# A change to a kernel

A Trainium2 kernel in raw Bass. Each change is traced through the code before it is run; then its result is given, and at the end why.

## The inputs

From the reference program:

~~~python
kernel_name = 'mk_flamingo_gated_d1_seqx_r8_b3ad37'
~~~

The reference program's inputs, by name, type and shape:

~~~text
x: float32 [4, 256, 256]
ctx_1024: float32 [4, 256, 128]
g_xattn: float32 [1]
g_ffn: float32 [1]
L0_xattn_in_proj_w: float32 [256, 128]
L0_xattn_conv_w: float32 [256, 4]
L0_xattn_conv_b: float32 [256]
L0_xattn_x_proj_w: float32 [40, 256]
L0_xattn_dt_proj_w: float32 [256, 8]
L0_xattn_dt_proj_b: float32 [256]
L0_xattn_A_log: float32 [256, 16]
L0_xattn_D: float32 [256]
L0_ffn_gate_w: float32 [8, 256]
L0_ffn_shared_wg: float32 [352, 256]
L0_ffn_shared_wu: float32 [352, 256]
L0_ffn_shared_wd: float32 [256, 352]
L0_ffn_exp_wg: float32 [8, 176, 256]
L0_ffn_exp_wu: float32 [8, 176, 256]
L0_ffn_exp_wd: float32 [8, 256, 176]
~~~

## The kernel

This version passes the check below.

~~~python
from contextlib import ExitStack
import numpy as np
import concourse.bass as bass
from concourse import mybir
F32 = mybir.dt.float32
BF16 = mybir.dt.bfloat16
U32 = mybir.dt.uint32
ALU = mybir.AluOpType
ACT = mybir.ActivationFunctionType
P = 128
B, L, D = 4, 256, 256
DM, DI, DS, DC, DR = 128, 256, 16, 4, 8
EH = DI // P
LH = L // P
KT = D // P
NE, FF = 8, 176
NU = NE + 2
FCAT = NU * FF
FB = (FCAT + P - 1) // P
LASTF = FCAT - (FB - 1) * P
SCALE = 2.5
EPS = 1e-5
PC_CONVW = 0
PC_CONVB = PC_CONVW + EH * DC
PC_DTB = PC_CONVB + EH
PC_D = PC_DTB + EH
PC_ALOG = PC_D + EH
PC_GX = PC_ALOG + EH * DS
PC_GF = PC_GX + 1
PC_IOTA = PC_GF + 1
NPC = PC_IOTA + NE
XROWS = 3 * 2 * DS
XM = XROWS + DR
DA_RING, DBU_RING, PROD_RING, HT_RING = 2, 3, 3, 3
UNITS = B * LH * NU
GROUPS = [(0, 4), (4, 8), (8, 12), (12, FB)]
NG = len(GROUPS)
def group_last_unit(g):
    return (min(GROUPS[g][1] * P, FCAT) - 1) // FF
def schedule():
    order = [("load", 0)]
    order += [(t, 0) for t in ("project", "conv", "silu_u", "xproj", "split", "dt", "delta", "first")]
    order.append(("spread_b", 0))
    steps = B * DS
    before = {6: (["project"], ["conv"]), 7: ([], ["silu_u"]), 8: (["xproj"], ["split"]), 9: (["dt"], []),
              10: ([], ["delta"])}
    behind = {1: ([], ["gate_y"]), 2: (["to_tokens"], ["residual"]), 3: ([], ["norm"]), 4: (["to_features"], []),
              5: (["logits"], ["route"])}
    z = {0: ["z_stats"], 12: ["z_norm"], 14: ["z_gate"]}
    unit_at = {}
    for u in range(UNITS):
        b, j = divmod(u, LH * NU)
        unit_at.setdefault(DS * (b + 1) + 5 + j * DS // (LH * NU), []).append(u)
    for s in range(DS * (B + 1) + 5 + DS):
        b, n = divmod(s, DS)
        units = unit_at.get(s, [])
        if units:
            order.append(("up", units[0]))
        if 1 <= s <= steps:
            order.append(("spread_c", s - 1))
        if units:
            order.append(("gate", units[0]))
        fill, follow = [], []
        if b + 1 < B and n in before:
            fill += [(t, b + 1) for t in before[n][0]]
            follow += [(t, b + 1) for t in before[n][1]]
        if 1 <= b <= B and n in behind:
            fill += [(t, b - 1) for t in behind[n][0]]
            follow += [(t, b - 1) for t in behind[n][1]]
        if b < B and n in z:
            follow += [(t, b) for t in z[n]]
        if s < steps:
            order.append(("scan", s))
        if s % 2 == 0 and s + 2 < DS:
            order.append(("spread_b", s // 2 + 1))
        order += fill
        if units:
            order.append(("mul", units[0]))
        order += follow
        if 1 <= s <= steps:
            order.append(("prod", s - 1))
        for u in units[1:]:
            order += [("up", u), ("gate", u), ("mul", u)]
    return order + [("flush", UNITS)]
def mixer(nc, ctxT, x, params, w_in, w_x, w_dt, w_gate, w_up, w_down, ident_in, sel_in, out):
    order = schedule()
    with ExitStack() as stack:
        def sb(name, shape, dt=F32):
            return stack.enter_context(nc.sbuf_tensor(name, shape, dt))
        def ps(name, shape, dt=F32):
            return stack.enter_context(nc.psum_tensor(name, shape, dt))
        def sem(name):
            return stack.enter_context(nc.semaphore(name))
        ctx_sb = sb("ctx_sb", [P, B, L])
        x_sb = sb("x_sb", [P, B, LH, D])
        par = sb("par", [P, NPC])
        win = sb("win", [P, DI])
        wx = sb("wx", [P, EH, XM])
        wdt = sb("wdt", [P, DI])
        wg = sb("wg", [P, KT, NE])
        wup = sb("wup", [P, KT, NU, 2 * FF])
        wdn = sb("wdn", [P, FB, D])
        ident = sb("ident", [P, P])
        sel = sb("sel", [P, 2 * DS, P], BF16)
        cwh = sb("cwh", [P, EH * DC + EH])
        aneg = sb("aneg", [P, EH * DS])
        aexp = sb("aexp", [P, EH * DS])
        gtanh = sb("gtanh", [P, 2])
        gates = sb("gates", [P, 2])
        minus_half = sb("minus_half", [P, B * LH])
        zst = sb("zst", [P, B * LH, 6])
        zmv = sb("zmv", [P, B * LH, 2])
        zve = sb("zve", [P, B * LH])
        zrs = sb("zrs", [P, B * LH])
        zn = sb("zn", [P, LH, L])
        zt = sb("zt", [P, LH, L])
        sz = sb("sz", [P, 2, LH, L])
        xh = sb("xh", [P, 2, EH, L])
        tu = sb("tu", [P, EH, L])
        u = sb("u", [P, 2, EH, L])
        xraw = sb("xraw", [P, EH, L])
        xdbl = sb("xdbl", [P, L])
        parts = sb("parts", [XROWS, 2, L], BF16)
        rest1 = sb("rest1", [2 * 2 * DS, L])
        rest2 = sb("rest2", [2 * DS, L])
        dabs = sb("dabs", [P, EH, L])
        dexp = sb("dexp", [P, EH, L])
        dln = sb("dln", [P, EH, L])
        drel = sb("drel", [P, EH, L])
        dy = sb("dy", [P, EH, L])
        dnc = sb("dnc", [P, EH, L])
        dsum = sb("dsum", [P, EH, L])
        delta = sb("delta", [P, 2, EH, L])
        du = sb("du", [P, 2, EH, L])
        uD = sb("uD", [P, 2, EH, L])
        bb = sb("bb", [P, 2, DS, L])
        dbu = sb("dbu", [P, DBU_RING, EH, L])
        hs = sb("hs", [P, 2, EH, L])
        prod = sb("prod", [P, PROD_RING, EH, L])
        acc = sb("acc", [P, 2, EH, L])
        ysum = sb("ysum", [P, EH, L])
        yg = sb("yg", [P, EH, L])
        x2 = x_sb
        st2 = sb("st2", [P, LH, 6])
        mv2 = sb("mv2", [P, LH, 2])
        ve2 = sb("ve2", [P, LH])
        rs2 = sb("rs2", [P, LH])
        hn = sb("hn", [P, LH, D])
        hnT = sb("hnT", [P, 2, KT, L])
        rex = sb("rex", [P, LH * NE])
        rs1 = sb("rs1", [P, LH * NE])
        score = sb("score", [P, LH * NE])
        top = sb("top", [P, LH, 8])
        topi = sb("topi", [P, LH, 8], U32)
        topf = sb("topf", [P, LH, 2])
        den = sb("den", [P, LH])
        rden = sb("rden", [P, LH])
        topw = sb("topw", [P, LH, 2])
        pick = sb("pick", [P, LH, 2, NE])
        wtok = sb("wtok", [P, 2, LH, NE])
        tg = sb("tg", [P, 2, FF])
        ag = sb("ag", [P, 2, FF])
        hcat = sb("hcat", [P, 2, FCAT])
        hT = sb("hT", [P, HT_RING, 4 * P])
        outb = sb("outb", [P, 2, D])
        brows = nc.dram_tensor("brows", (B, DS, L), F32).ap()
        psA = ps("psA", [P, DA_RING, EH, L])
        psC = ps("psC", [P, 2, 512])
        psM = ps("psM", [P, 512])
        psU = ps("psU", [P, 2, 512])
        psD = ps("psD", [P, 2, D])
        d_par, d_ctx0, d_ctx, d_win, d_wx = sem("d_par"), sem("d_ctx0"), sem("d_ctx"), sem("d_win"), sem("d_wx")
        d_wdt, d_id, d_sel, d_x0, d_x = sem("d_wdt"), sem("d_id"), sem("d_sel"), sem("d_x0"), sem("d_x")
        d_wg, d_wup, d_wdn = sem("d_wg"), sem("d_wup"), sem("d_wdn")
        d_brow, d_bb = sem("d_brow"), sem("d_bb")
        d_out = [sem("d_out0"), sem("d_out1")]
        s_half, s_aexp, s_aneg, s_gt, s_gates = sem("s_half"), sem("s_aexp"), sem("s_aneg"), sem("s_gt"), sem("s_gates")
        s_mh, s_zero = sem("s_mh"), sem("s_zero")
        s_zst, s_zmv, s_zve, s_zrs, s_zn, s_zt, s_sz = (sem("s_zst"), sem("s_zmv"), sem("s_zve"), sem("s_zrs"),
                                                       sem("s_zn"), sem("s_zt"), sem("s_sz"))
        s_xin, s_xh, s_tap, s_tu, s_u = sem("s_xin"), sem("s_xh"), sem("s_tap"), sem("s_tu"), sem("s_u")
        s_xdbl, s_xd, s_hi, s_rest, s_parts = sem("s_xdbl"), sem("s_xd"), sem("s_hi"), sem("s_rest"), sem("s_parts")
        s_dtp, s_soft, s_del, s_delta, s_du, s_uD = (sem("s_dtp"), sem("s_soft"), sem("s_del"), sem("s_delta"),
                                                    sem("s_du"), sem("s_uD"))
        s_bps, s_bb, s_cps, s_dA, s_dbu = sem("s_bps"), sem("s_bb"), sem("s_cps"), sem("s_dA"), sem("s_dbu")
        s_scan, s_prod, s_add, s_nsum = sem("s_scan"), sem("s_prod"), sem("s_add"), sem("s_nsum")
        s_ys, s_yg, s_yT, s_x2, s_st2, s_mv2, s_ve2, s_rs2 = (sem("s_ys"), sem("s_yg"), sem("s_yT"), sem("s_x2"),
                                                             sem("s_st2"), sem("s_mv2"), sem("s_ve2"), sem("s_rs2"))
        s_hn, s_hT2, s_hnT, s_log, s_rex, s_rt, s_w = (sem("s_hn"), sem("s_hT2"), sem("s_hnT"), sem("s_log"),
                                                       sem("s_rex"), sem("s_rt"), sem("s_w"))
        s_up, s_tanh, s_ag, s_mul, s_tr, s_ht, s_dn, s_fin = (sem("s_up"), sem("s_tanh"), sem("s_ag"), sem("s_mul"),
                                                             sem("s_tr"), sem("s_ht"), sem("s_dn"), sem("s_fin"))
        s_chain = sem("s_chain")
        Wh = cwh[:, 0:EH * DC].rearrange("p (h k) -> p h k", h=EH)
        def wide(ap, n):
            return ap.unsqueeze(1).broadcast_to([ap.shape[0], n, ap.shape[1]])
        def on_pe(m):
            return m < DS and m % 2 == 1
        def added(m):
            if on_pe(m):
                return s_nsum, m // 2 + 1
            return s_add, (m // 2 + 1 if m < DS else m - DS // 2 + 1)
        def groups_after(unit, lag):
            u0 = unit - lag
            if u0 < 0 or u0 >= UNITS:
                return []
            t, j = divmod(u0, NU)
            return [NG * t + g for g in range(NG) if group_last_unit(g) == j]
        block = stack.enter_context(nc.Block())
        @block.sync
        def _(sp):
            sp.dma_start(ctx_sb[:, 0, :], ctxT[:, 0, :]).then_inc(d_ctx0, 16)
            sp.dma_start(wx[:, :, :], w_x).then_inc(d_wx, 16)
            sp.dma_start(sel[0:XROWS, :, :], sel_in).then_inc(d_sel, 16)
            sp.dma_start(x_sb[:, 0], x[0].rearrange("(h p) d -> p h d", p=P)).then_inc(d_x0, 16)
            sp.dma_start(ctx_sb[:, 1:B, :], ctxT[:, 1:B, :]).then_inc(d_ctx, 16)
            for b in range(1, B):
                sp.dma_start(x_sb[:, b], x[b].rearrange("(h p) d -> p h d", p=P)).then_inc(d_x, 16)
            sp.dma_start(wg[:, :, :], w_gate).then_inc(d_wg, 16)
            for k in range(KT):
                sp.dma_start(wup[:, k], w_up[:, k]).then_inc(d_wup, 16)
            sp.dma_start(wdn[:, 0:FB - 1, :], w_down[0:(FB - 1) * P].rearrange("(f p) d -> p f d", p=P)).then_inc(d_wdn, 16)
            sp.dma_start(wdn[0:LASTF, FB - 1, :], w_down[(FB - 1) * P:FCAT]).then_inc(d_wdn, 16)
            for task, i in order:
                if task == "xproj" and i >= 1:
                    sp.wait_ge(s_xd, i + 1)
                    sp.dma_start(brows[i], xdbl[0:DS, :]).then_inc(d_brow, 16)
                elif task == "split" and i >= 1:
                    sp.wait_ge(d_brow, 16 * i)
                    if i >= 2:
                        sp.wait_ge(s_dbu, DS * (i - 1))
                    sp.dma_start(bb[:, i % 2], brows[i].unsqueeze(0).broadcast_to([P, DS, L])).then_inc(d_bb, 16)
                elif task in ("gate", "flush"):
                    for unit in ([i] if task == "gate" else range(UNITS, UNITS + 4)):
                        for g in groups_after(unit, 4):
                            t, q = divmod(g, NG)
                            if q == NG - 1:
                                b, h = divmod(t, LH)
                                sp.wait_ge(s_fin, t + 1)
                                sp.dma_start(out[b, h * P:(h + 1) * P, :], outb[:, t % 2, :]).then_inc(d_out[t % 2], 16)
            for q in d_out:
                sp.wait_ge(q, 16 * B * LH // 2)
        @block.tensor
        def _(pe):
            psM_read = []
            def take_misc(reader, value):
                if psM_read:
                    pe.wait_ge(*psM_read.pop())
                psM_read.append((reader, value))
            def spread_b(k):
                b = 2 * k // DS
                take_misc(s_bb, k + 1)
                pe.wait_ge(s_parts, b + 1)
                for i in range(2):
                    last = pe.matmul(psM[:, i * L:(i + 1) * L], sel[0:XROWS, (2 * k + i) % DS, :], parts[:, b % 2, :],
                                     start=True, stop=True)
                last.then_inc(s_bps, 1)
            for task, i in order:
                if task == "project":
                    take_misc(s_xh, (EH + 1) * (i + 1))
                    if i == 0:
                        pe.wait_ge(d_ctx0, 16)
                        pe.wait_ge(d_win, 16)
                    if i == 1:
                        pe.wait_ge(d_ctx, 16)
                    for h in range(EH):
                        last = pe.matmul(psM[:, h * L:(h + 1) * L], win[:, h * P:(h + 1) * P], ctx_sb[:, i, :],
                                         start=True, stop=True)
                    last.then_inc(s_xin, 1)
                elif task == "xproj":
                    take_misc(s_xd, i + 1)
                    if i == 0:
                        pe.wait_ge(d_wx, 16)
                    pe.wait_ge(s_u, i + 1)
                    for h in range(EH):
                        last = pe.matmul(psM[0:XM, 0:L], wx[:, h, :], u[:, i % 2, h, :], start=(h == 0), stop=(h == EH - 1))
                    last.then_inc(s_xdbl, 1)
                elif task == "dt":
                    take_misc(s_soft, 6 * i + 4)
                    if i == 0:
                        pe.wait_ge(d_wdt, 16)
                    pe.wait_ge(s_xd, i + 1)
                    for h in range(EH):
                        last = pe.matmul(psM[:, h * L:(h + 1) * L], wdt[XROWS:XM, h * P:(h + 1) * P],
                                         xdbl[XROWS:XM, :], start=True, stop=True)
                    last.then_inc(s_dtp, 1)
                elif task == "spread_b":
                    if i == 0:
                        pe.wait_ge(d_sel, 16)
                    spread_b(i)
                elif task == "spread_c":
                    b, n = divmod(i, DS)
                    if i == 0:
                        pe.wait_ge(d_sel, 16)
                    if i % DS == 0:
                        pe.wait_ge(s_parts, b + 1)
                    if i >= 2:
                        pe.wait_ge(s_prod, i - 1)
                    pe.matmul(psC[:, i % 2, 0:L], sel[0:XROWS, DS + n, :], parts[:, b % 2, :],
                              start=True, stop=True).then_inc(s_cps, 1)
                elif task == "prod" and on_pe(i):
                    if i == 1:
                        pe.wait_ge(d_id, 16)
                    pe.wait_ge(s_prod, i + 1)
                    pe.matmul(psD[:, :, :], ident[:, :], prod[:, i % PROD_RING], start=(i == 1),
                              stop=(i == DS - 1)).then_inc(s_nsum, 1)
                elif task == "to_tokens":
                    take_misc(s_x2, i + 1)
                    pe.wait_ge(s_yg, i + 1)
                    for lh in range(LH):
                        for h in range(EH):
                            last = pe.transpose(psM[:, lh * D + h * P:lh * D + (h + 1) * P],
                                                yg[:, h, lh * P:(lh + 1) * P], ident[:, :])
                    last.then_inc(s_yT, 1)
                elif task == "to_features":
                    take_misc(s_hnT, i + 1)
                    pe.wait_ge(s_hn, LH * (i + 1))
                    for k in range(KT):
                        for lh in range(LH):
                            last = pe.transpose(psM[:, k * L + lh * P:k * L + (lh + 1) * P],
                                                hn[:, lh, k * P:(k + 1) * P], ident[:, :])
                    last.then_inc(s_hT2, 1)
                elif task == "logits":
                    take_misc(s_rex, i + 1)
                    if i == 0:
                        pe.wait_ge(d_wg, 16)
                    pe.wait_ge(s_hnT, i + 1)
                    for lh in range(LH):
                        for k in range(KT):
                            last = pe.matmul(psM[:, lh * NE:(lh + 1) * NE], hnT[:, i % 2, k, lh * P:(lh + 1) * P],
                                             wg[:, k, :], start=(k == 0), stop=(k == KT - 1))
                    last.then_inc(s_log, 1)
                if task in ("up", "flush"):
                    for unit in ([i] if task == "up" else range(UNITS, UNITS + 4)):
                        if unit < UNITS:
                            t, j = divmod(unit, NU)
                            b, lh = divmod(t, LH)
                            if unit == 0:
                                pe.wait_ge(d_wup, 16 * KT)
                            pe.wait_ge(s_hnT, b + 1)
                            if unit >= 2:
                                pe.wait_ge(s_mul, unit - 1)
                            for k in range(KT):
                                last = pe.matmul(psU[:, unit % 2, 0:2 * FF], hnT[:, b % 2, k, lh * P:(lh + 1) * P],
                                                 wup[:, k, j, :], start=(k == 0), stop=(k == KT - 1))
                            last.then_inc(s_up, 1)
                        for g in groups_after(unit, 2):
                            t, q = divmod(g, NG)
                            take_misc(s_ht, g + 1)
                            pe.wait_ge(s_mul, unit - 1)
                            for f in range(*GROUPS[q]):
                                m = P if f < FB - 1 else LASTF
                                c = (f - GROUPS[q][0]) * P
                                last = pe.transpose(psM[0:m, c:c + P], hcat[:, t % 2, f * P:f * P + m], ident[:, :])
                            last.then_inc(s_tr, 1)
                        for g in groups_after(unit, 3):
                            t, q = divmod(g, NG)
                            if g == 0:
                                pe.wait_ge(d_wdn, 32)
                            if q == 0 and t >= 1:
                                pe.wait_ge(s_fin, t)
                            if q == 0 and t == 0:
                                pe.wait_ge(s_ys, 1)
                            pe.wait_ge(s_ht, g + 1)
                            for f in range(*GROUPS[q]):
                                m = P if f < FB - 1 else LASTF
                                c = (f - GROUPS[q][0]) * P
                                last = pe.matmul(psD[:, 0, :], hT[0:m, g % HT_RING, c:c + P], wdn[0:m, f, :],
                                                 start=(f == 0), stop=(f == FB - 1))
                            last.then_inc(s_dn, 1)
        @block.scalar
        def _(act):
            act.dma_start(par[:, :], params).then_inc(d_par, 16)
            act.dma_start(win[:, :], w_in).then_inc(d_win, 16)
            act.dma_start(wdt[XROWS:XM, :], w_dt).then_inc(d_wdt, 16)
            act.dma_start(ident[:, :], ident_in).then_inc(d_id, 16)
            def exps(m):
                b, n = divmod(m, DS)
                if n == 0:
                    act.wait_ge(s_delta, b + 1)
                if m == 0:
                    act.wait_ge(s_aneg, 1)
                    act.wait_ge(s_zero, 1)
                if m >= DA_RING:
                    act.wait_ge(s_scan, m - DA_RING + 1)
                for h in range(EH):
                    last = act.activation(psA[:, m % DA_RING, h, 1:L], delta[:, b % 2, h, 1:L], ACT.Exp,
                                          scale=aneg[:, h * DS + n:h * DS + n + 1])
                last.then_inc(s_dA, 1)
            def copy_b(k):
                act.wait_ge(s_bps, k + 1)
                act.copy(bb[:, 0, 2 * k:2 * k + 2, :].rearrange("p s l -> p (s l)"), psM[:, :]).then_inc(s_bb, 1)
            for task, i in order:
                if task == "load":
                    act.wait_ge(d_par, 16)
                    act.activation(gtanh[:, :], par[:, PC_GX:PC_GX + 2], ACT.Tanh).then_inc(s_gt, 1)
                    act.activation(aexp[:, :], par[:, PC_ALOG:PC_ALOG + EH * DS], ACT.Exp).then_inc(s_aexp, 1)
                elif task == "project":
                    act.wait_ge(s_xin, i + 1)
                    if i == 0:
                        act.wait_ge(s_half, 1)
                    if i >= 2:
                        act.wait_ge(s_u, i - 1)
                    for h in range(EH):
                        act.activation(xh[:, i % 2, h, :], psM[:, h * L:(h + 1) * L], ACT.Identity,
                                       scale=Wh[:, h, DC - 1:DC],
                                       bias=cwh[:, EH * DC + h:EH * DC + h + 1]).then_inc(s_xh, 1)
                    if i >= 1:
                        act.wait_ge(s_tap, EH * (DC - 1) * i)
                    act.copy(xraw[:, :, :].rearrange("p h l -> p (h l)"), psM[:, :]).then_inc(s_xh, 1)
                elif task == "silu_u":
                    act.wait_ge(s_tap, EH * (DC - 1) * (i + 1))
                    if i >= 1:
                        act.wait_ge(s_u, i)
                    act.activation(tu[:, :, :], xh[:, i % 2], ACT.Tanh).then_inc(s_tu, 1)
                elif task == "xproj":
                    act.wait_ge(s_xdbl, i + 1)
                    if i >= 1:
                        act.wait_ge(s_dtp, i)
                        act.wait_ge(s_rest, i)
                    if i >= 2:
                        act.wait_ge(d_brow, 16 * (i - 1))
                    act.copy(xdbl[0:XM, :], psM[0:XM, 0:L]).then_inc(s_xd, 1)
                    if i >= 2:
                        act.wait_ge(s_cps, DS * (i - 1))
                    if i == 2:
                        act.wait_ge(s_bps, DS // 2)
                    act.wait_ge(s_xd, i + 1)
                    act.copy(parts[:, i % 2, :], xdbl[0:XROWS, :]).then_inc(s_hi, 1)
                elif task == "dt":
                    act.preload_act_table_set("natural_log_exp_and_others")
                    act.wait_ge(s_dtp, i + 1)
                    if i >= 1:
                        act.wait_ge(s_delta, i)
                    for h in range(EH):
                        act.activation(dabs[:, h, :], psM[:, h * L:(h + 1) * L], ACT.Abs,
                                       bias=par[:, PC_DTB + h:PC_DTB + h + 1]).then_inc(s_soft, 1)
                    for h in range(EH):
                        last = act.activation(drel[:, h, :], psM[:, h * L:(h + 1) * L], ACT.Relu,
                                              bias=par[:, PC_DTB + h:PC_DTB + h + 1])
                        last.then_inc(s_soft, 1)
                    act.wait_ge(s_soft, 6 * i + 2)
                    act.activation(dexp[:, :, :], dabs[:, :, :], ACT.Exp, scale=-1.0).then_inc(s_soft, 1)
                    act.wait_ge(s_soft, 6 * i + 5)
                    act.activation(dln[:, :, :], dexp[:, :, :], ACT.Ln, bias=1.0).then_inc(s_soft, 1)
                    if i >= 2:
                        act.wait_ge(*added(DS * (i - 2)))
                    for h in range(EH):
                        act.activation(uD[:, i % 2, h, :], u[:, i % 2, h, :], ACT.Copy,
                                       scale=par[:, PC_D + h:PC_D + h + 1]).then_inc(s_uD, 1)
                elif task == "spread_b":
                    copy_b(i)
                elif task == "first":
                    exps(0)
                elif task == "scan":
                    if i + 1 < B * DS:
                        exps(i + 1)
                elif task == "z_gate":
                    act.wait_ge(s_zn, LH * (i + 1))
                    if i >= 1:
                        act.wait_ge(s_sz, i)
                    act.activation(zt[:, :, :], zn[:, :, :], ACT.Tanh, scale=0.5).then_inc(s_zt, 1)
                elif task == "to_features":
                    act.wait_ge(s_hT2, i + 1)
                    if i >= 2:
                        act.wait_ge(s_up, LH * NU * (i - 1))
                    act.copy(hnT[:, i % 2, :, :].rearrange("p k l -> p (k l)"), psM[:, :]).then_inc(s_hnT, 1)
                elif task == "logits":
                    act.wait_ge(s_log, i + 1)
                    if i >= 1:
                        act.wait_ge(s_w, i)
                    act.activation(rex[:, :], psM[:, 0:LH * NE], ACT.Exp, scale=-1.0).then_inc(s_rex, 1)
                if task in ("up", "flush"):
                    for unit in ([i] if task == "up" else range(UNITS, UNITS + 4)):
                        if unit < UNITS:
                            act.wait_ge(s_up, unit + 1)
                            if unit >= 2:
                                act.wait_ge(s_ag, unit - 1)
                            act.activation(tg[:, unit % 2, :], psU[:, unit % 2, 0:FF], ACT.Tanh,
                                           scale=0.5).then_inc(s_tanh, 1)
                        for g in groups_after(unit, 2):
                            q = g % NG
                            act.wait_ge(s_tr, g + 1)
                            if g >= HT_RING:
                                act.wait_ge(s_dn, g - HT_RING + 1)
                            full = sum(1 for f in range(*GROUPS[q]) if f < FB - 1) * P
                            last = act.copy(hT[:, g % HT_RING, 0:full], psM[:, 0:full])
                            if q == NG - 1:
                                last = act.copy(hT[0:LASTF, g % HT_RING, full:full + P], psM[0:LASTF, full:full + P])
                            last.then_inc(s_ht, 1)
        @block.vector
        def _(dve):
            links = [0]
            def link(ins):
                links[0] += 1
                ins.then_inc(s_chain, 1)
                dve.wait_ge(s_chain, links[0])
            def mul(unit):
                t, j = divmod(unit, NU)
                b, lh = divmod(t, LH)
                if j == 0 and t >= 2:
                    dve.wait_ge(s_tr, NG * (t - 1))
                dve.wait_ge(s_ag, unit + 1)
                dst = hcat[:, t % 2, j * FF:(j + 1) * FF]
                up = psU[:, unit % 2, FF:2 * FF]
                if j < 2:
                    last = dve.tensor_tensor(dst, ag[:, unit % 2, :], up, ALU.mult)
                else:
                    if j == 2:
                        dve.wait_ge(s_w, b + 1)
                    last = dve.scalar_tensor_tensor(dst, up, wtok[:, b % 2, lh, j - 2:j - 1], ag[:, unit % 2, :],
                                                    ALU.mult, ALU.mult)
                last.then_inc(s_mul, 1)
            for task, i in order:
                if task == "load":
                    dve.memset(psA[:, :, :, 0:1], 0.0).then_inc(s_zero, 1)
                    dve.memset(minus_half[:, :], -0.5).then_inc(s_mh, 1)
                    dve.wait_ge(d_par, 16)
                    dve.tensor_scalar(cwh[:, :], par[:, PC_CONVW:PC_DTB], 0.5, None, ALU.mult).then_inc(s_half, 1)
                    dve.wait_ge(s_gt, 1)
                    dve.tensor_scalar(gates[:, :], gtanh[:, :], 0.5, None, ALU.mult).then_inc(s_gates, 1)
                    dve.wait_ge(s_aexp, 1)
                    dve.tensor_scalar(aneg[:, :], aexp[:, :], -1.0, None, ALU.mult).then_inc(s_aneg, 1)
                elif task == "conv":
                    dve.wait_ge(s_xh, (EH + 1) * (i + 1))
                    if i == 0:
                        dve.wait_ge(s_half, 1)
                    for k in range(DC - 1):
                        back = DC - 1 - k
                        for h in range(EH):
                            done = EH * ((DC - 1) * i + k) + h
                            if k >= 1:
                                dve.wait_ge(s_tap, done - 1)
                            dve.scalar_tensor_tensor(xh[:, i % 2, h, back:L], xraw[:, h, 0:L - back],
                                                     Wh[:, h, k:k + 1], xh[:, i % 2, h, back:L],
                                                     ALU.mult, ALU.add).then_inc(s_tap, 1)
                elif task == "silu_u":
                    dve.wait_ge(s_tu, i + 1)
                    if i >= 2:
                        dve.wait_ge(s_uD, EH * (i - 1))
                    dve.scalar_tensor_tensor(u[:, i % 2], tu[:, :, :], 1.0, xh[:, i % 2], ALU.add,
                                             ALU.mult).then_inc(s_u, 1)
                elif task == "split":
                    dve.wait_ge(s_hi, i + 1)
                    m1, m2 = 2 * 2 * DS, 2 * DS
                    dve.tensor_tensor(rest1[:, :], xdbl[0:m1, :], parts[0:m1, i % 2, :], ALU.subtract).then_inc(s_rest, 1)
                    dve.wait_ge(s_rest, i + 1)
                    link(dve.tensor_copy(parts[0:m1, i % 2, :], rest1[:, :]))
                    link(dve.tensor_tensor(rest2[:, :], rest1[0:m2, :], parts[0:m2, i % 2, :], ALU.subtract))
                    dve.tensor_copy(parts[0:m2, i % 2, :], rest2[:, :]).then_inc(s_parts, 1)
                elif task == "delta":
                    dve.wait_ge(s_soft, 6 * i + 5)
                    link(dve.tensor_scalar(dy[:, :, :], dexp[:, :, :], 1.0, None, ALU.add))
                    link(dve.scalar_tensor_tensor(dnc[:, :, :], dy[:, :, :], -1.0, dexp[:, :, :], ALU.add, ALU.subtract))
                    link(dve.tensor_tensor(dsum[:, :, :], drel[:, :, :], dnc[:, :, :], ALU.subtract))
                    dve.wait_ge(s_soft, 6 * i + 6)
                    if i >= 2:
                        dve.wait_ge(s_dA, DS * (i - 1))
                        dve.wait_ge(s_dbu, DS * (i - 1))
                    dve.tensor_tensor(delta[:, i % 2], dln[:, :, :], dsum[:, :, :], ALU.add).then_inc(s_delta, 1)
                    dve.wait_ge(s_delta, i + 1)
                    dve.tensor_tensor(du[:, i % 2], delta[:, i % 2], u[:, i % 2], ALU.mult).then_inc(s_du, 1)
                elif task == "scan":
                    dve.wait_ge(s_dA, i + 1)
                    dve.wait_ge(s_dbu, i + 1)
                    if i >= 2:
                        dve.wait_ge(s_prod, i - 1)
                    flat = "p h l -> p (h l)"
                    dve.tensor_tensor_scan(hs[:, i % 2].rearrange(flat), psA[:, i % DA_RING].rearrange(flat),
                                           dbu[:, i % DBU_RING].rearrange(flat), 0.0, ALU.mult, ALU.add).then_inc(s_scan, 1)
                elif task == "prod":
                    dve.wait_ge(s_scan, i + 1)
                    dve.wait_ge(s_cps, i + 1)
                    if i >= PROD_RING:
                        dve.wait_ge(*added(i - PROD_RING))
                    dve.tensor_tensor(prod[:, i % PROD_RING], hs[:, i % 2], wide(psC[:, i % 2, 0:L], EH),
                                      ALU.mult).then_inc(s_prod, 1)
                elif task == "z_stats":
                    if i == 0:
                        dve.wait_ge(d_x0, 16)
                    if i == 1:
                        dve.wait_ge(d_x, 16 * (B - 1))
                    for h in range(LH):
                        dve.bn_stats(zst[:, i * LH + h, :], x_sb[:, i, h, :]).then_inc(s_zst, 1)
                    dve.wait_ge(s_zst, LH * (i + 1))
                    for h in range(LH):
                        dve.bn_aggr(zmv[:, i * LH + h, :], zst[:, i * LH + h, :]).then_inc(s_zmv, 1)
                elif task == "z_norm":
                    dve.wait_ge(s_zrs, i + 1)
                    dve.wait_ge(s_zmv, LH * (i + 1))
                    if i >= 1:
                        dve.wait_ge(s_zt, i)
                    for h in range(LH):
                        c = i * LH + h
                        dve.tensor_scalar(zn[:, h, :], x_sb[:, i, h, :], zmv[:, c, 0:1], zrs[:, c:c + 1],
                                          ALU.subtract, ALU.mult).then_inc(s_zn, 1)
                elif task == "z_gate":
                    dve.wait_ge(s_zt, i + 1)
                    dve.scalar_tensor_tensor(sz[:, i % 2], zt[:, :, :], 1.0, zn[:, :, :], ALU.add,
                                             ALU.mult).then_inc(s_sz, 1)
                elif task == "gate_y":
                    dve.wait_ge(s_sz, i + 1)
                    if i >= 1:
                        dve.wait_ge(s_yT, i)
                    if i == 0:
                        dve.wait_ge(s_nsum, DS // 2)
                        dve.wait_ge(*added(DS - 2))
                        dve.tensor_tensor(ysum[:, :, :], psD[:, :, :], acc[:, 0], ALU.add).then_inc(s_ys, 1)
                        dve.wait_ge(s_ys, 1)
                        y = ysum[:, :, :]
                    else:
                        dve.wait_ge(*added(DS * (i + 1) - 1))
                        y = acc[:, i % 2]
                    dve.tensor_tensor(yg[:, :, :], y, sz[:, i % 2], ALU.mult).then_inc(s_yg, 1)
                elif task == "residual":
                    dve.wait_ge(s_yT, i + 1)
                    if i == 0:
                        dve.wait_ge(s_gates, 1)
                    dve.scalar_tensor_tensor(x2[:, i].rearrange("p h d -> p (h d)"), psM[:, :], gates[:, 0:1],
                                             x_sb[:, i].rearrange("p h d -> p (h d)"), ALU.mult, ALU.add).then_inc(s_x2, 1)
                    dve.wait_ge(s_x2, i + 1)
                    for h in range(LH):
                        dve.bn_stats(st2[:, h, :], x2[:, i, h, :]).then_inc(s_st2, 1)
                    dve.wait_ge(s_st2, LH * (i + 1))
                    if i >= 1:
                        dve.wait_ge(s_rs2, i)
                    for h in range(LH):
                        dve.bn_aggr(mv2[:, h, :], st2[:, h, :]).then_inc(s_mv2, 1)
                elif task == "norm":
                    dve.wait_ge(s_rs2, i + 1)
                    dve.wait_ge(s_mv2, LH * (i + 1))
                    if i >= 1:
                        dve.wait_ge(s_hT2, i)
                    for h in range(LH):
                        dve.tensor_scalar(hn[:, h, :], x2[:, i, h, :], mv2[:, h, 0:1], rs2[:, h:h + 1],
                                          ALU.subtract, ALU.mult).then_inc(s_hn, 1)
                elif task == "route":
                    dve.wait_ge(s_rex, i + 1)
                    link(dve.tensor_scalar(rs1[:, :], rex[:, :], 1.0, None, ALU.add))
                    link(dve.reciprocal(score[:, :], rs1[:, :]))
                    for h in range(LH):
                        last = dve.max(top[:, h, :], score[:, h * NE:(h + 1) * NE])
                    link(last)
                    for h in range(LH):
                        last = dve.max_index(topi[:, h, :], top[:, h, :], score[:, h * NE:(h + 1) * NE])
                    link(last)
                    dve.tensor_copy(topf[:, :, :], topi[:, :, 0:2])
                    link(dve.scalar_tensor_tensor(den[:, :], top[:, :, 0], 1e-20, top[:, :, 1], ALU.add, ALU.add))
                    link(dve.reciprocal(rden[:, :], den[:, :]))
                    link(dve.scalar_tensor_tensor(topw[:, :, :], top[:, :, 0:2], SCALE,
                                                  rden[:, :].unsqueeze(2).broadcast_to([P, LH, 2]), ALU.mult, ALU.mult))
                    for h in range(LH):
                        for r in range(2):
                            last = dve.tensor_scalar(pick[:, h, r, :], par[:, PC_IOTA:PC_IOTA + NE], topf[:, h, r:r + 1],
                                                     topw[:, h, r:r + 1], ALU.is_equal, ALU.mult)
                    link(last)
                    dve.tensor_tensor(wtok[:, i % 2], pick[:, :, 0, :], pick[:, :, 1, :], ALU.add).then_inc(s_w, 1)
                elif task == "mul":
                    mul(i)
                if task in ("gate", "flush"):
                    for unit in ([i] if task == "gate" else range(UNITS, UNITS + 4)):
                        if unit < UNITS:
                            dve.wait_ge(s_tanh, unit + 1)
                            dve.scalar_tensor_tensor(ag[:, unit % 2, :], tg[:, unit % 2, :], 1.0,
                                                     psU[:, unit % 2, 0:FF], ALU.add, ALU.mult).then_inc(s_ag, 1)
                        for g in groups_after(unit, 4):
                            t, q = divmod(g, NG)
                            if q == NG - 1:
                                b, lh = divmod(t, LH)
                                dve.wait_ge(s_dn, g + 1)
                                if t >= 2:
                                    dve.wait_ge(d_out[t % 2], 16 * (t // 2))
                                dve.scalar_tensor_tensor(outb[:, t % 2, :], psD[:, 0, :], gates[:, 1:2],
                                                         x2[:, b, lh, :], ALU.mult, ALU.add).then_inc(s_fin, 1)
        @block.gpsimd
        def _(pool):
            def times_b(m):
                b, n = divmod(m, DS)
                if n == 0:
                    pool.wait_ge(s_du, b + 1)
                if b == 0 and n % 2 == 0:
                    pool.wait_ge(s_bb, n // 2 + 1)
                if b >= 1 and n == 0:
                    pool.wait_ge(d_bb, 16 * b)
                if m >= DBU_RING:
                    pool.wait_ge(s_scan, m - DBU_RING + 1)
                pool.tensor_tensor(dbu[:, m % DBU_RING], du[:, b % 2], wide(bb[:, b % 2, n, :], EH),
                                   ALU.mult).then_inc(s_dbu, 1)
            for task, i in order:
                if task == "spread_b" and i == 0:
                    times_b(0)
                elif task == "scan":
                    if i + 1 < B * DS:
                        times_b(i + 1)
                elif task == "prod" and not on_pe(i):
                    b, n = divmod(i, DS)
                    pool.wait_ge(s_prod, i + 1)
                    if n == 0:
                        pool.wait_ge(s_uD, EH * (b + 1))
                        if b >= 2:
                            pool.wait_ge(s_yg, b - 1)
                        before = uD[:, b % 2]
                    else:
                        pool.wait_ge(*added(i - 2 if b == 0 else i - 1))
                        before = acc[:, b % 2]
                    pool.tensor_tensor(acc[:, b % 2], before, prod[:, i % PROD_RING], ALU.add).then_inc(s_add, 1)
                elif task == "z_stats":
                    pool.wait_ge(s_zmv, LH * (i + 1))
                    if i == 0:
                        pool.wait_ge(s_mh, 1)
                    c = slice(i * LH, (i + 1) * LH)
                    pool.tensor_scalar(zve[:, c], zmv[:, c, 1], EPS, None, ALU.add).then_inc(s_zve, 1)
                    pool.wait_ge(s_zve, i + 1)
                    pool.tensor_tensor(zrs[:, c], zve[:, c], minus_half[:, c], ALU.pow).then_inc(s_zrs, 1)
                elif task == "residual":
                    pool.wait_ge(s_mv2, LH * (i + 1))
                    if i >= 1:
                        pool.wait_ge(s_hn, LH * i)
                    pool.tensor_scalar(ve2[:, :], mv2[:, :, 1], EPS, None, ALU.add).then_inc(s_ve2, 1)
                    pool.wait_ge(s_ve2, i + 1)
                    pool.tensor_tensor(rs2[:, :], ve2[:, :], minus_half[:, 0:LH], ALU.pow).then_inc(s_rs2, 1)
def kernel(**inputs):
    import concourse.bacc as bacc
    import ml_dtypes
    from concourse.bass_utils import run_bass_kernel_spmd
    a = {k: np.asarray(v) for k, v in inputs.items()}
    def halves(w):
        return w.reshape(w.shape[0], -1, P).transpose(2, 1, 0)
    def channels(w):
        return w.reshape(EH, P, -1).transpose(1, 0, 2).reshape(P, -1)
    params = np.concatenate([
        channels(a["L0_xattn_conv_w"]), channels(a["L0_xattn_conv_b"]), channels(a["L0_xattn_dt_proj_b"]),
        channels(a["L0_xattn_D"]), channels(a["L0_xattn_A_log"]),
        np.broadcast_to(a["g_xattn"].reshape(1, 1), (P, 1)), np.broadcast_to(a["g_ffn"].reshape(1, 1), (P, 1)),
        np.broadcast_to(np.arange(NE, dtype=np.float32), (P, NE))], axis=1)
    wx = a["L0_xattn_x_proj_w"]
    gate = np.concatenate([a["L0_ffn_shared_wg"].reshape(2, FF, D), a["L0_ffn_exp_wg"]])
    up = np.concatenate([a["L0_ffn_shared_wu"].reshape(2, FF, D), a["L0_ffn_exp_wu"]])
    both = np.concatenate([gate, up], axis=1)
    rows = np.arange(XROWS) % (2 * DS)
    arrays = {
        "ctxT": a["ctx_1024"].transpose(2, 0, 1),
        "x": a["x"],
        "params": params,
        "w_in": a["L0_xattn_in_proj_w"].T,
        "w_x": halves(np.concatenate([wx[DR:], wx[DR:], wx[DR:], wx[:DR]])),
        "w_dt": a["L0_xattn_dt_proj_w"].T,
        "w_gate": halves(a["L0_ffn_gate_w"]),
        "w_up": both.reshape(NU, 2 * FF, KT, P).transpose(3, 2, 0, 1),
        "w_down": np.concatenate([a["L0_ffn_shared_wd"].T, a["L0_ffn_exp_wd"].transpose(0, 2, 1).reshape(NE * FF, D)]),
        "ident": np.eye(P, dtype=np.float32),
        "sel": np.broadcast_to((rows[:, None] == np.arange(2 * DS))[:, :, None], (XROWS, 2 * DS, P)).astype(ml_dtypes.bfloat16),
    }
    arrays = {f"in_{k}": np.ascontiguousarray(v) for k, v in arrays.items()}
    nc = bacc.Bacc("TRN2", target_bir_lowering=False, num_devices=1)
    args = [nc.dram_tensor(k, v.shape, mybir.dt.from_np(v.dtype), kind="ExternalInput").ap() for k, v in arrays.items()]
    out = nc.dram_tensor("out_0", (B, L, D), F32, kind="ExternalOutput").ap()
    mixer(nc, *args, out)
    return run_bass_kernel_spmd(nc, [arrays], core_ids=[0]).results[0]["out_0"]
~~~

## The check

Each version is built for the chip and then run in the instruction-level simulator with its race detector on. The run must end, and the outputs must be finite and agree with the reference within bounds. A version can fail by a data race, a semaphore race, a deadlock, NaN or inf, wrong values, a read of memory that it has not written, or a refusal by the build. The simulator fills memory that was never written with NaN and refuses most reads of bytes that still belong to an earlier tile.

## Change 1, to the kernel above

~~~diff
--- before.py
+++ after.py
@@ -33,25 +33,28 @@
 XM = XROWS + DR
 DA_RING, DBU_RING, PROD_RING, HT_RING = 2, 3, 3, 3
 UNITS = B * LH * NU
+FIRST_UNIT = 6
 GROUPS = [(0, 4), (4, 8), (8, 12), (12, FB)]
 NG = len(GROUPS)
 def group_last_unit(g):
     return (min(GROUPS[g][1] * P, FCAT) - 1) // FF
 def schedule():
+    steps = B * DS
+    before = {3: (["project"], ["project_out"], []), 4: ([], [], ["tap0"]), 5: ([], [], ["tap1"]),
+              6: ([], [], ["tap2"]), 7: ([], ["tanh_u"], ["silu_u"]), 8: (["xproj"], ["xproj_out"], []),
+              9: (["dt"], ["dt_out"], ["split"]), 10: ([], ["softplus"], []), 11: ([], ["skip"], ["delta"])}
+    behind = {1: ([], [], ["gate_y"]), 2: (["to_tokens"], [], ["residual"]), 3: ([], [], ["norm"]),
+              4: (["to_features"], ["to_features_out"], []), 5: (["logits"], ["logits_out"], []), 6: ([], [], ["route"])}
+    z = {0: ["z_stats"], 12: ["z_norm"], 14: ["z_gate"]}
     order = [("load", 0)]
-    order += [(t, 0) for t in ("project", "conv", "silu_u", "xproj", "split", "dt", "delta", "first")]
-    order.append(("spread_b", 0))
-    steps = B * DS
-    before = {6: (["project"], ["conv"]), 7: ([], ["silu_u"]), 8: (["xproj"], ["split"]), 9: (["dt"], []),
-              10: ([], ["delta"])}
-    behind = {1: ([], ["gate_y"]), 2: (["to_tokens"], ["residual"]), 3: ([], ["norm"]), 4: (["to_features"], []),
-              5: (["logits"], ["route"])}
-    z = {0: ["z_stats"], 12: ["z_norm"], 14: ["z_gate"]}
+    for n in sorted(before):
+        order += [(t, 0) for part in before[n] for t in part]
+    order += [("first", 0), ("spread_b", 0)]
     unit_at = {}
     for u in range(UNITS):
         b, j = divmod(u, LH * NU)
-        unit_at.setdefault(DS * (b + 1) + 5 + j * DS // (LH * NU), []).append(u)
-    for s in range(DS * (B + 1) + 5 + DS):
+        unit_at.setdefault(DS * (b + 1) + FIRST_UNIT + j * DS // (LH * NU), []).append(u)
+    for s in range(DS * (B + 1) + FIRST_UNIT + DS):
         b, n = divmod(s, DS)
         units = unit_at.get(s, [])
         if units:
@@ -60,25 +63,24 @@
             order.append(("spread_c", s - 1))
         if units:
             order.append(("gate", units[0]))
-        fill, follow = [], []
-        if b + 1 < B and n in before:
-            fill += [(t, b + 1) for t in before[n][0]]
-            follow += [(t, b + 1) for t in before[n][1]]
-        if 1 <= b <= B and n in behind:
-            fill += [(t, b - 1) for t in behind[n][0]]
-            follow += [(t, b - 1) for t in behind[n][1]]
+        fill, read, follow = [], [], []
+        for table, of in ((behind, b - 1), (before, b + 1)):
+            if 0 <= of < B and n in table:
+                for a, part in zip((fill, read, follow), table[n]):
+                    a += [(t, of) for t in part]
         if b < B and n in z:
             follow += [(t, b) for t in z[n]]
+        order += fill
         if s < steps:
             order.append(("scan", s))
+        if units:
+            order.append(("mul", units[0]))
+        order += read
+        if 1 <= s <= steps:
+            order.append(("prod", s - 1))
+        order += follow
         if s % 2 == 0 and s + 2 < DS:
             order.append(("spread_b", s // 2 + 1))
-        order += fill
-        if units:
-            order.append(("mul", units[0]))
-        order += follow
-        if 1 <= s <= steps:
-            order.append(("prod", s - 1))
         for u in units[1:]:
             order += [("up", u), ("gate", u), ("mul", u)]
     return order + [("flush", UNITS)]
@@ -225,7 +227,7 @@
                 if task == "xproj" and i >= 1:
                     sp.wait_ge(s_xd, i + 1)
                     sp.dma_start(brows[i], xdbl[0:DS, :]).then_inc(d_brow, 16)
-                elif task == "split" and i >= 1:
+                elif task == "dt" and i >= 1:
                     sp.wait_ge(d_brow, 16 * i)
                     if i >= 2:
                         sp.wait_ge(s_dbu, DS * (i - 1))
@@ -395,7 +397,7 @@
                     act.wait_ge(d_par, 16)
                     act.activation(gtanh[:, :], par[:, PC_GX:PC_GX + 2], ACT.Tanh).then_inc(s_gt, 1)
                     act.activation(aexp[:, :], par[:, PC_ALOG:PC_ALOG + EH * DS], ACT.Exp).then_inc(s_aexp, 1)
-                elif task == "project":
+                elif task == "project_out":
                     act.wait_ge(s_xin, i + 1)
                     if i == 0:
                         act.wait_ge(s_half, 1)
@@ -408,12 +410,12 @@
                     if i >= 1:
                         act.wait_ge(s_tap, EH * (DC - 1) * i)
                     act.copy(xraw[:, :, :].rearrange("p h l -> p (h l)"), psM[:, :]).then_inc(s_xh, 1)
-                elif task == "silu_u":
+                elif task == "tanh_u":
                     act.wait_ge(s_tap, EH * (DC - 1) * (i + 1))
                     if i >= 1:
                         act.wait_ge(s_u, i)
                     act.activation(tu[:, :, :], xh[:, i % 2], ACT.Tanh).then_inc(s_tu, 1)
-                elif task == "xproj":
+                elif task == "xproj_out":
                     act.wait_ge(s_xdbl, i + 1)
                     if i >= 1:
                         act.wait_ge(s_dtp, i)
@@ -427,8 +429,7 @@
                         act.wait_ge(s_bps, DS // 2)
                     act.wait_ge(s_xd, i + 1)
                     act.copy(parts[:, i % 2, :], xdbl[0:XROWS, :]).then_inc(s_hi, 1)
-                elif task == "dt":
-                    act.preload_act_table_set("natural_log_exp_and_others")
+                elif task == "dt_out":
                     act.wait_ge(s_dtp, i + 1)
                     if i >= 1:
                         act.wait_ge(s_delta, i)
@@ -439,10 +440,13 @@
                         last = act.activation(drel[:, h, :], psM[:, h * L:(h + 1) * L], ACT.Relu,
                                               bias=par[:, PC_DTB + h:PC_DTB + h + 1])
                         last.then_inc(s_soft, 1)
+                elif task == "softplus":
+                    act.preload_act_table_set("natural_log_exp_and_others")
                     act.wait_ge(s_soft, 6 * i + 2)
                     act.activation(dexp[:, :, :], dabs[:, :, :], ACT.Exp, scale=-1.0).then_inc(s_soft, 1)
                     act.wait_ge(s_soft, 6 * i + 5)
                     act.activation(dln[:, :, :], dexp[:, :, :], ACT.Ln, bias=1.0).then_inc(s_soft, 1)
+                elif task == "skip":
                     if i >= 2:
                         act.wait_ge(*added(DS * (i - 2)))
                     for h in range(EH):
@@ -460,12 +464,12 @@
                     if i >= 1:
                         act.wait_ge(s_sz, i)
                     act.activation(zt[:, :, :], zn[:, :, :], ACT.Tanh, scale=0.5).then_inc(s_zt, 1)
-                elif task == "to_features":
+                elif task == "to_features_out":
                     act.wait_ge(s_hT2, i + 1)
                     if i >= 2:
                         act.wait_ge(s_up, LH * NU * (i - 1))
                     act.copy(hnT[:, i % 2, :, :].rearrange("p k l -> p (k l)"), psM[:, :]).then_inc(s_hnT, 1)
-                elif task == "logits":
+                elif task == "logits_out":
                     act.wait_ge(s_log, i + 1)
                     if i >= 1:
                         act.wait_ge(s_w, i)
@@ -521,19 +525,18 @@
                     dve.tensor_scalar(gates[:, :], gtanh[:, :], 0.5, None, ALU.mult).then_inc(s_gates, 1)
                     dve.wait_ge(s_aexp, 1)
                     dve.tensor_scalar(aneg[:, :], aexp[:, :], -1.0, None, ALU.mult).then_inc(s_aneg, 1)
-                elif task == "conv":
+                elif task in ("tap0", "tap1", "tap2"):
+                    k = int(task[-1])
+                    back = DC - 1 - k
                     dve.wait_ge(s_xh, (EH + 1) * (i + 1))
                     if i == 0:
                         dve.wait_ge(s_half, 1)
-                    for k in range(DC - 1):
-                        back = DC - 1 - k
-                        for h in range(EH):
-                            done = EH * ((DC - 1) * i + k) + h
-                            if k >= 1:
-                                dve.wait_ge(s_tap, done - 1)
-                            dve.scalar_tensor_tensor(xh[:, i % 2, h, back:L], xraw[:, h, 0:L - back],
-                                                     Wh[:, h, k:k + 1], xh[:, i % 2, h, back:L],
-                                                     ALU.mult, ALU.add).then_inc(s_tap, 1)
+                    for h in range(EH):
+                        if k >= 1:
+                            dve.wait_ge(s_tap, EH * ((DC - 1) * i + k - 1) + h + 1)
+                        dve.scalar_tensor_tensor(xh[:, i % 2, h, back:L], xraw[:, h, 0:L - back],
+                                                 Wh[:, h, k:k + 1], xh[:, i % 2, h, back:L],
+                                                 ALU.mult, ALU.add).then_inc(s_tap, 1)
                 elif task == "silu_u":
                     dve.wait_ge(s_tu, i + 1)
                     if i >= 2:
~~~

### Trace

1. The diff in order.
 - Constants: `FIRST_UNIT = 6` replaces the literal 5.
 - `schedule()`: three-part tables (fill, read, follow). Prologue follows sorted `before`. Step order is now up, spread_c, gate, fill, scan, mul, read, prod, follow, spread_b, extra units. `route` moves to n=6, `project` to n=3.
 - SP: the `bb` load moves from `split` to `dt` (d_brow, s_dbu, d_bb).
 - ACT: readers renamed `project_out`, `tanh_u`, `xproj_out`, `dt_out`, `to_features_out`, `logits_out`; `softplus` and `skip` split off from dt (psM, xh, tu, xdbl, parts, dexp, dln, uD). The table preload moves into `softplus`.
 - DVE: `conv` becomes `tap0..2` (xh, xraw, s_tap).

2. Names. ACT handles project_out, tanh_u, xproj_out, dt_out, softplus, skip, to_features_out and logits_out; DVE handles tap0-2, silu_u, split, delta, gate_y, residual, norm, route; PE handles project, xproj, dt, to_tokens, to_features, logits. Every emitted name has its owner. In the inner loop `a += [...]` extends the lists themselves, so fill, read and follow do fill. The range `0 <= of < B` gives batches 1..3 from `before` in blocks 0..2, and 0..3 from `behind` in blocks 1..4, as previously.

3. Prologue: project, project_out, tap0, tap1, tap2, tanh_u, silu_u, xproj, xproj_out, dt, dt_out, split, softplus, skip, delta, first, spread_b 0. `exps(0)` needs s_delta 1, set in delta. spread_b 0 needs s_soft 4 (two Abs, two Relu, all in dt_out) and s_parts 1 from split. Each wait points backward.

4. Taps. Old value `done - 1` = 2*(3i+k)+h-1. New value is `EH * ((DC - 1) * i + k - 1) + h + 1` = 2*(3i+k)-2+h+1, the same. For i=1, k=2, h=1: both are 10, the tenth increment, which is tap1 h=1 of batch 1. This matters because the Trainium skill's VectorE page says the drain does not make a same-engine read-after-write safe. `project_out(i)` overwrites xraw after s_tap 6i, and xh[:, i%2] after s_u i-1. Both hold with taps spread over n=4..6.

5. Could psM be overwritten before its reader? `take_misc` waits on the preceding user's reader in PE's own order. At s=8: xproj(1) first waits for the preceding user; spread_b(5) waits s_xd 2, set in xproj_out(1) earlier in ACT's order. At s=9: dt(1) waits s_bb 6. At s=10: spread_b(6) waits s_soft 10, the fourth increment of dt_out(1). At s=18: to_tokens(0) is read by DVE residual in follow; the next user is a later up, waiting s_x2 1. An extra unit's up stands after follow, so it never waits on a later task. No cycle, no PE write against a read in that bank.

6. Does running fill ahead of scan stall something circular? to_tokens(0) at 18 needs gate_y(0) at 17; to_features at 20 needs norm at 19; logits at 21 needs hnT from 20; xproj at n=8 needs silu_u at n=7; dt at n=9 needs xproj_out at n=8. scan s needs exps(s) and times_b(s), issued at scan s-1. prod(s-1) needs spread_c(s-1), in the same step ahead of any fill. DVE's added(s-4) is supplied by prod tasks of step s-3. Nothing points forward.

7. spread_b at the end of even steps: times_b(2) is issued at scan 1 and needs s_bb 2 from spread_b(1) at the end of step 0. times_b(14) at scan 13 needs spread_b(7) at step 12. Met.

8. ACT's split of dt. s_soft still goes 4 then 2 per batch: softplus waits 6i+2 and 6i+5, delta waits 6i+5 and 6i+6 at n=11. dt_out(i) waits s_delta i before replacing dabs/drel, and that wait also covers dexp/dln later on the queue. skip reads u[:, i%2]; its visibility comes from the s_dtp wait in dt_out, since PE waited s_u before xproj. It writes uD after added(DS*(i-2)): for i=3 that is s_add 9, the add of m=16, the reader. silu_u(2) waits s_uD 2, set by skip(0). Pool's first add of batch 1 waits s_uD 4, from s=11.

9. Table preload: by the ScalarE page of the Trainium skill, Exp and Ln share that set and relu/abs/copy are in every set. The Abs/Relu before the preload lose nothing.

10. The moved `bb` load. DMA 2 (s=25) overwrites bb[:, 0] after s_dbu 16, so batch 0's reads are done; copy_b's writes are covered through s_bb. Could two d_bb loads be outstanding while Pool waits for 16? DMA 2 needs s_xd 3, which ACT sets in xproj_out(2) at s=24, behind exps(25), which waits s_scan 24; scan 23 needed s_dbu 24, beyond times_b(16), which waited d_bb 16. Ordered. Batch 3 is the same plus 16. times_b(16) at scan 15 finds its load issued at s=9.

11. xdbl and parts. xproj_out(i) waits s_dtp i, s_rest i, d_brow 16(i-1) before xdbl, and for parts s_cps 16(i-1). Split at n=9 is finished before the next n=8 of a later block. spread_c(16) at s=17 waits s_parts 2.

12. Later phases. Batch b's units begin at n=6 with j=0,1 and end at offset 15 (n=21); the next batch starts at 22, so order is monotone. j=2 multiplies at n=7 and waits s_w b+1 from route at n=6. Last unit is at s=64+21=85, below the bound 102. logits_out(i) replaces rex after s_w i. hnT(2) at s=52 waits s_up 20, long issued.

13. gate_y now stands after prod. gate_y(0) at s=17 waits s_nsum 8 (prod 15 at s=16) and s_add 8. For batch 1, added(31) comes from Pool's prod at s=32, gate_y at s=33. Pool's first write of acc for batch 2 waits s_yg 1. psD is reused by the down matmul only after s_ys 1.

14. Weighing: no forward wait, lost order or shared bank access was found. The riskiest new access is skip's read of u and write of uD apart from dt, closed by `act.wait_ge(s_dtp, i + 1)` ahead in dt_out and `act.wait_ge(*added(DS * (i - 2)))`. The forecast is a pass.

Verdict before the run: it passes the check (chance of passing: 94 in 100).

### Result

The version passed the check.

## Why change 1 passed

A near version deadlocked:

~~~text
DeadlockException: Deadlock detected!
simulate(): machine quiescent with 14 timeline(s) still parked — deadlock:
  Core 0: DVE waits for an instruction of its own.
  Core 0: DVE is stuck at I-2063 (TensorScalarPtr, kernel.py:514): s_w (Sem170) is 0 and must be >= 1. DVE I-2091 (TensorTensor, kernel.py:659) would add 1, but comes 17 instructions after this wait, on the same engine; 3 more instructions would add to it.
  Core 0: ACT is stuck at I-1224 (EventSemaphore, just before kernel.py:416): s_tap (Sem133) is 16 and must be >= 18. DVE I-2094 (TensorScalarPtr, kernel.py:536) would add 1, but comes 19 instructions after I-2063, where DVE is stuck; 7 more instructions would add to it.
[cut]
~~~

From that version to this one:

~~~diff
--- before.py
+++ after.py
@@ -34,4 +34,5 @@
 DA_RING, DBU_RING, PROD_RING, HT_RING = 2, 3, 3, 3
 UNITS = B * LH * NU
+FIRST_UNIT = 6
 GROUPS = [(0, 4), (4, 8), (8, 12), (12, FB)]
 NG = len(GROUPS)
@@ -53,6 +54,6 @@
     for u in range(UNITS):
         b, j = divmod(u, LH * NU)
-        unit_at.setdefault(DS * (b + 1) + 5 + j * DS // (LH * NU), []).append(u)
-    for s in range(DS * (B + 1) + 5 + DS):
+        unit_at.setdefault(DS * (b + 1) + FIRST_UNIT + j * DS // (LH * NU), []).append(u)
+    for s in range(DS * (B + 1) + FIRST_UNIT + DS):
         b, n = divmod(s, DS)
         units = unit_at.get(s, [])
~~~

The easiest break is the routing weight. DVE's `mul(unit)` at `j == 2` executes `dve.wait_ge(s_w, b + 1)`, and `s_w` is raised only by DVE's own `route`. The new order, like the old one, puts `mul` of a step's first unit ahead of `follow`, and `route` now stands in `follow` at n=6 instead of n=5.

In the near version units begin at n=5. Unit 2 lands at 16 + 5 + 2*16//20 = 22, the step of `route` for batch 0. `mul(2)` is then issued before `route`, on the same in-order queue. The message says so: DVE stuck with `s_w` 0, must be >= 1, and its producer 17 instructions later on the same engine. ACT's park at `s_tap` 16 of 18 follows: `tap2` of batch 2 stands behind the stuck wait, in the same step.

`FIRST_UNIT = 6` moves unit 2 to step 23, one after `route` at 22. Later batches repeat this 16 steps apart. Units 0 and 1 share step 22 but never wait on `s_w`.

The deciding rule, from the code and the message: an engine's wait must not precede, on its own queue, the only increments that meet it.

On a chip. No chip run of this version is shown, and a pass in the simulator leaves that open.

The trace in hindsight. The forecast was right. Step 12 decided it: `j=2` multiplies at n=7 and `route` is at n=6. It gives the margin of one step but does not spell out that `mul` precedes `follow`, so step 14 names a different access as the riskiest. Step 5 is false at "the next user is a later up, waiting s_x2 1": the next user of psM after `to_tokens` of batch 0 at step 18 is `project` of batch 2 at step 19, and it is that task which waits for `s_x2` 1. The pass in the simulator agrees with the absence of a cycle in steps 6 and 7.

To carry over. When a schedule change moves a producer later or a consumer ahead of the follow-up tasks of its step, compute the exact step and in-step position of the first consumer that waits on a semaphore its own engine raises.
